# Interleaving the layer-0 normalisation with the adjacency steps, and re-staggering the layer-1 projection, transpose and attention-input pipeline across PE, ACT and DVE

A Trainium2 kernel in raw Bass, reviewed for correctness before it was run.

## The reference

~~~python
import numpy as np
import jax
import jax.numpy as jnp
def _softmax(x, axis=-1):
    return jax.nn.softmax(x, axis=axis)
def _gelu(x):
    return jax.nn.gelu(x, approximate=True)
def _silu(x):
    return jax.nn.silu(x)
def _sigmoid(x):
    return jax.nn.sigmoid(x)
def _layernorm(x, axis=-1, eps=1e-5):
    m = jnp.mean(x, axis=axis, keepdims=True)
    v = jnp.var(x, axis=axis, keepdims=True)
    return (x - m) / jnp.sqrt(v + eps)
def _scatter_add(tgt, idx, src, axis=0):
    return tgt.at[idx].add(src)
def _segment_sum(src, seg, n):
    return jax.ops.segment_sum(src, seg, n)
kernel_name = 'mk_adj_preln_d2_adj_128_79e8d4'
def setup_inputs(seed: int = 0):
    np.random.seed(seed)
    _w = jnp.asarray
    def _rec_inputs():
        import jax
        import jax.numpy as jnp
        _gk = jax.random.key(seed)
        x = -0.0005207 + 1.001 * jax.random.normal(jax.random.fold_in(_gk, 1), (8192, 128), jnp.float32)
        _w = (1.0 + jnp.arange(8192, dtype=jnp.float32)) ** -0.5
        _w = _w / _w.mean()
        _pij = jnp.clip(0.00390625 * _w[:, None] * _w[None, :], 0.0, 1.0)
        _a = jax.random.uniform(jax.random.fold_in(_gk, 2), (8192, 8192)) < _pij
        _a = jnp.logical_or(_a, jnp.eye(8192, dtype=bool))
        _af = _a.astype(jnp.float32)
        _af = _af * jax.random.uniform(jax.random.fold_in(_gk, 3), (8192, 8192), jnp.float32, 0.05, 1)
        adj = _af
        return x, adj
    x, adj = _rec_inputs()
    def _L0_gnn_setup():
        import jax, jax.numpy as jnp
        import numpy as np
        N = 16384
        IN_DIM = 128
        OUT_DIM = 128
        def _message(X, A, W):
            deg = jnp.sum(A, axis=1, keepdims=True)
            A_norm = A / jnp.where(deg > 0, deg, 1.0)
            return A_norm @ X @ W
        key = jax.random.key(seed)
        k1, k2, k3, k4 = jax.random.split(key, 4)
        X = jax.random.normal(k1, (N, IN_DIM), dtype=jnp.float32)
        A = jax.random.uniform(k2, (N, N), dtype=jnp.float32)
        W_in = jax.random.normal(k3, (IN_DIM, OUT_DIM), dtype=jnp.float32) / np.sqrt(IN_DIM)
        W_out = jax.random.normal(k4, (IN_DIM, OUT_DIM), dtype=jnp.float32) / np.sqrt(IN_DIM)
        return {'X': X, 'A': A, 'W_in': W_in, 'W_out': W_out}
    _L0_gnn_all = _L0_gnn_setup()
    _L0_gnn_in = {k: v for k, v in _L0_gnn_all.items() if k in ('W_in', 'W_out', )}
    del _L0_gnn_all
    def _L1_gnn_setup():
        import jax, jax.numpy as jnp
        import numpy as np
        NEG = -9000000000000000.0
        ALPHA = 0.2
        key = jax.random.key(seed)
        k1, k2, k3, k4, k5 = jax.random.split(key, 5)
        N, F_in, F_out = (8192, 128, 128)
        x = jax.random.normal(k1, (N, F_in), dtype=jnp.float32)
        adj = jax.random.randint(k2, (N, N), 0, 2).astype(jnp.float32)
        W = jax.random.normal(k3, (F_in, F_out), dtype=jnp.float32) * (1.0 / np.sqrt(F_in))
        a1 = jax.random.normal(k4, (F_out,), dtype=jnp.float32) * (1.0 / np.sqrt(2 * F_out))
        a2 = jax.random.normal(k5, (F_out,), dtype=jnp.float32) * (1.0 / np.sqrt(2 * F_out))
        a_bias = jnp.zeros((1,), dtype=jnp.float32)
        return {'x': x, 'adj': adj, 'W': W, 'a1': a1, 'a2': a2, 'a_bias': a_bias}
    _L1_gnn_all = _L1_gnn_setup()
    _L1_gnn_in = {k: v for k, v in _L1_gnn_all.items() if k in ('W', 'a1', 'a2', 'a_bias', )}
    del _L1_gnn_all
    return {
        "x": x,
        "adj": adj,
        "L0_gnn_W_in": _L0_gnn_in["W_in"],
        "L0_gnn_W_out": _L0_gnn_in["W_out"],
        "L1_gnn_W": _L1_gnn_in["W"],
        "L1_gnn_a1": _L1_gnn_in["a1"],
        "L1_gnn_a2": _L1_gnn_in["a2"],
        "L1_gnn_a_bias": _L1_gnn_in["a_bias"],
    }
def reference(x, adj, L0_gnn_W_in, L0_gnn_W_out, L1_gnn_W, L1_gnn_a1, L1_gnn_a2, L1_gnn_a_bias):
    import jax
    import jax.numpy as jnp
    def _L0_gnn_ref(X, A, W_in, W_out):
        import jax, jax.numpy as jnp
        import numpy as np
        N = 16384
        IN_DIM = 128
        OUT_DIM = 128
        def _message(X, A, W):
            deg = jnp.sum(A, axis=1, keepdims=True)
            A_norm = A / jnp.where(deg > 0, deg, 1.0)
            return A_norm @ X @ W
        X_in = _message(X, A, W_in)
        X_out = _message(X, A.T, W_out)
        return X_in + X_out
    def _L1_gnn_ref(x, adj, W, a1, a2, a_bias):
        import jax, jax.numpy as jnp
        import numpy as np
        NEG = -9000000000000000.0
        ALPHA = 0.2
        h = x @ W
        s1 = h @ a1
        s2 = h @ a2
        e = jax.nn.leaky_relu(s1[:, None] + s2[None, :] + a_bias[0], negative_slope=ALPHA)
        e = jnp.where(adj > 0, e, NEG)
        attention = jax.nn.softmax(e, axis=1)
        return attention @ h
    h = jnp.maximum(_layernorm(x, axis=-1), 0.0)
    x = x + _L0_gnn_ref(h, adj, L0_gnn_W_in, L0_gnn_W_out)
    h = jnp.maximum(_layernorm(x, axis=-1), 0.0)
    x = x + _L1_gnn_ref(h, adj, L1_gnn_W, L1_gnn_a1, L1_gnn_a2, L1_gnn_a_bias)
    return x
_drawn_inputs = setup_inputs
def setup_inputs(seed=0):
    import zlib
    import numpy as np
    out = dict(_drawn_inputs(seed))
    spreads = {}
    factors = {}
    for name, (base, spread) in spreads.items():
        noise = np.random.default_rng([zlib.crc32(name.encode()), seed]).standard_normal(out[name].shape)
        drawn = base * np.exp(spread * noise) if base else spread * noise
        out[name] = jnp.asarray(drawn.astype(out[name].dtype))
    for name, factor in factors.items():
        out[name] = (out[name] * factor).astype(out[name].dtype)
    return out
~~~

## The kernel before

This version passed the check below.

Parts that the change does not touch are left out, as marked.

~~~python
from contextlib import ExitStack
import concourse.bass as bass
from concourse import mybir
F32 = mybir.dt.float32
F32R = mybir.dt.float32r
U8 = mybir.dt.uint8
ALU = mybir.AluOpType
ACT = mybir.ActivationFunctionType
AX_X = mybir.AxisListType.X
P = 128
EPS = 1e-5
SLOPE = 0.2
CAP = float(2.0 ** 90)
def graph_layers(nc, x, adj, w_in, w_out, w_att, a1, a2, a_bias, out):
    N, D = x.shape
    assert D == P
    NT = N // P
    IT = 4
    ROWS = IT * P
    IB = N // ROWS
    JT = 8
    COLS = JT * P
    CB = N // COLS
    STEPS = CB * IB
    SUB = JT // 2
    LNT = 8
    assert SUB == IT and CB * LNT == NT and IB == 2 * CB
    x_rows = x.rearrange("(c t p) d -> c p t d", p=P, t=LNT)
    adj_v = adj.rearrange("(b t p) (c w) -> b c p t w", t=IT, p=P, w=COLS)
    mask_dram = nc.dram_tensor("mask_scratch", (IB, P, NT, ROWS), U8, kind="Internal").ap()
    out_rows = out.rearrange("(b t p) d -> b p t d", t=IT, p=P)
    with ExitStack() as whole:
        def keep(name, shape, dt=F32):
            return whole.enter_context(nc.sbuf_tensor(name, shape, dt))
        in_sum = keep("in_sum", [P, N])
        out_sum = keep("out_sum", [P, N])
        row_parts = keep("row_parts", [P, NT, CB])
        col_parts = keep("col_parts", [P, NT, IB])
        ident = keep("ident", [P, P])
        eps = keep("eps", [P, 1])
        stats = keep("stats", [P, 2, LNT, 6])
        moments = keep("moments", [P, 2, LNT, 2])
        std = keep("std", [P, 2, LNT])
        rstd0 = keep("rstd0", [P, 2, LNT])
        newton = keep("newton", [P, 2, LNT])
        rstd = keep("rstd", [P, 2, LNT])
        shift = keep("shift", [P, 2, LNT])
        waits_done = whole.enter_context(nc.semaphore("waits_done"))
        def wait_alone(eng, sem, value):
            eng.wait_ge(sem, value)
            eng.sem_inc(waits_done, 1)
        STATS_CHAIN, FACTORS_CHAIN = 1, 5
        def norm_stats(dve, T, q, row_tile, chain, before, stats_ready):
            for t in range(T):
                ins = dve.bn_stats(stats[:, q, t, :], row_tile(t))
            ins.then_inc(chain, 1)
            wait_alone(dve, chain, before + 1)
            for t in range(T):
                ins = dve.bn_aggr(moments[:, q, t, :], stats[:, q, t, :])
            ins.then_inc(stats_ready, 1)
        def norm_factors(dve, T, q, chain, before, factors_ready):
            r0, nt, r = rstd0[:, q, 0:T], newton[:, q, 0:T], rstd[:, q, 0:T]
            dve.reciprocal(r0, std[:, q, 0:T]).then_inc(chain, 1)
            dve.wait_ge(chain, before + 1)
            dve.tensor_tensor(nt, r0, r0, ALU.mult).then_inc(chain, 1)
            dve.wait_ge(chain, before + 2)
            dve.scalar_tensor_tensor(out=nt, in0=moments[:, q, 0:T, 1], scalar=EPS,
                                     in1=nt, op0=ALU.add, op1=ALU.mult).then_inc(chain, 1)
            dve.wait_ge(chain, before + 3)
            dve.tensor_scalar(nt, nt, -0.5, 1.5, ALU.mult, ALU.add).then_inc(chain, 1)
            dve.wait_ge(chain, before + 4)
            dve.tensor_tensor(r, r0, nt, ALU.mult).then_inc(chain, 1)
            dve.wait_ge(chain, before + 5)
            dve.scalar_tensor_tensor(out=shift[:, q, 0:T], in0=moments[:, q, 0:T, 0], scalar=-1.0,
                                     in1=r, op0=ALU.mult, op1=ALU.mult).then_inc(factors_ready, 1)
        with ExitStack() as ctx:
            def sb(name, shape, dt=F32):
                return ctx.enter_context(nc.sbuf_tensor(name, shape, dt))
            def sem(name):
                return ctx.enter_context(nc.semaphore(name))
            h0 = sb("h0", [P, N])
            a_tile = sb("a_tile", [P, 2, IT, COLS])
            lie_hi = sb("lie_hi", [P, 2, COLS], F32R)
            lie_lo = sb("lie_lo", [P, 2, COLS], F32R)
            turn_hi = sb("turn_hi", [P, 2, 2, ROWS], F32R)
            turn_lo = sb("turn_lo", [P, 2, 2, ROWS], F32R)
            mask = sb("mask", [P, 2, JT, ROWS], U8)
            rowh_hi = sb("rowh_hi", [P, 2, ROWS], F32R)
            rowh_lo = sb("rowh_lo", [P, 2, ROWS], F32R)
            colh_hi = sb("colh_hi", [P, COLS], F32R)
            colh_lo = sb("colh_lo", [P, COLS], F32R)
            turned = ctx.enter_context(nc.psum_tensor("turned", [P, 2, 2, ROWS], F32))
            acc_in = ctx.enter_context(nc.psum_tensor("acc_in", [P, 2, ROWS], F32))
            acc_out = ctx.enter_context(nc.psum_tensor("acc_out", [P, 2, COLS // 2], F32))
            TURN_SLOTS = LIE_SLOTS = ACC_SLOTS = 2
            LIE_CREDIT = 2 * SUB
            MASK_CREDIT = 16
            ORDER = [(True, 0), (True, 1), (False, 0), (False, 1), (True, 2), (False, 2), (True, 3), (False, 3)]
            x_loaded = [sem(f"x_loaded{c}") for c in range(CB)]
            a_loaded = [sem(f"a_loaded{i}") for i in range(2)]
            mask_stored = [sem(f"mask_stored{i}") for i in range(2)]
            ident_zero = sem("ident_zero")
            ident_ready = sem("ident_ready")
            eps_ready = sem("eps_ready")
            sum_cleared = sem("sum_cleared")
            ln_chain = sem("ln_chain")
            stats_ready = sem("stats_ready")
            sqrt_done = sem("sqrt_done")
            factors_ready = sem("factors_ready")
            h0_ready = sem("h0_ready")
            rowh_hi_done = sem("rowh_hi_done")
            rowh_ready = sem("rowh_ready")
            colh_hi_done = sem("colh_hi_done")
            colh_ready = sem("colh_ready")
            turned_done = sem("turned_done")
            turn_hi_done = sem("turn_hi_done")
# ... lines 117 to 126 left out
            def _(sp):
# ... lines 128 to 134 left out
                load(1, 0, 1)
                with sp.Fori(1, STEPS // 2) as g:
                    for par in range(2):
                        n = 2 * g + par
# ... lines 139 to 142 left out
                for par in range(2):
                    store_mask(STEPS - 2 + par, IB - 2 + par, CB - 1, par)
                for par in range(2):
                    sp.wait_ge(mask_stored[par], MASK_CREDIT + 16 * (STEPS // 2))
            @block.tensor
            def _(pe):
                def turn(n, u, par):
# ... lines 150 to 155 left out
                    ins.then_inc(turned_done, 1)
                def lying_product(n, u, par, first):
                    pe.wait_ge(lie_ready, SUB * n + u + 1)
                    hi, lo = (h[:, par, bass.ts(u, P)] for h in (rowh_hi, rowh_lo))
                    s = u % 2
                    for i, (h, a) in enumerate(((hi, lie_hi), (hi, lie_lo), (lo, lie_hi))):
                        for half in range(2):
                            ins = pe.matmul(acc_out[:, half, :], h, a[:, s, bass.ts(half, COLS // 2)],
                                            start=(first and u == 0 and i == 0), stop=(i == 2),
                                            skip_group_check=True)
                    ins.then_inc(lie_used, 1)
                def turned_product(n, u, par, c):
# ... lines 168 to 170 left out
                    for k in range(2):
                        hi, lo = (h[:, bass.ts(2 * u + k, P)] for h in (colh_hi, colh_lo))
                        for i, (h, a) in enumerate(((hi, turn_hi), (hi, turn_lo), (lo, turn_hi))):
                            ins = pe.matmul(acc_in[:, par, :], h, a[:, s, k, :],
                                            start=(u == 0 and k == 0 and i == 0),
                                            stop=(u == SUB - 1 and k == 1 and i == 2))
                    ins.then_inc(turn_used, 1)
                def pair(c, p, first):
                    for par in range(2):
                        n = IB * c + 2 * p + par
                        new = first and par == 0
                        pe.wait_ge(a_loaded[par], 16 * ((IB // 2) * c + p + 1))
                        turn(n, 0, par)
# ... lines 184 to 187 left out
                        turn(n, 1, par)
                        lying_product(n, 1, par, False)
                        pe.wait_ge(in_added, n + 1)
                        turned_product(n, 0, par, c)
                        turn(n, 2, par)
                        turned_product(n, 1, par, c)
                        turn(n, 3, par)
                        for u in range(2, SUB):
                            lying_product(n, u, par, False)
                            turned_product(n, u, par, c)
                pe.wait_ge(ident_ready, 1)
                with pe.Fori(0, CB) as c:
                    pair(c, 0, True)
                    with pe.Fori(1, IB // 2) as p:
                        pair(c, p, False)
            @block.scalar
            def _(act):
                for c in range(CB):
                    act.dma_start(out_sum[:, bass.ts(c, LNT * P)].rearrange("p (t d) -> p t d", d=P),
                                  x_rows[c]).then_inc(x_loaded[c], 16)
                def layer_norm(c):
                    act.wait_ge(stats_ready, c + 1)
                    nc.scalar.activation(std[:, 0, :], moments[:, 0, :, 1], ACT.Sqrt, bias=eps[:, 0:1]) \
                        .then_inc(sqrt_done, 1)
                    act.wait_ge(factors_ready, c + 1)
                    for t in range(LNT):
                        at = bass.ds((c * LNT + t) * P, P)
                        ins = nc.scalar.activation(h0[:, at], out_sum[:, at], ACT.Relu,
                                                   bias=shift[:, 0, t:t + 1], scale=rstd[:, 0, t:t + 1])
                    ins.then_inc(h0_ready, 1)
                def pair(c, p):
                    for par in range(2):
                        n = IB * c + 2 * p + par
                        b = 2 * p + par
                        act.wait_ge(a_loaded[par], 16 * ((IB // 2) * c + p + 1))
                        for lying, u in ORDER:
                            m = SUB * n + u
                            s = u % 2
                            if lying:
                                act.wait_ge(lie_used, m + LIE_CREDIT - LIE_SLOTS + 1)
                                nc.scalar.activation(lie_hi[:, s, :], a_tile[:, par, u, :], ACT.Copy,
                                                     accum_out=row_parts[:, b * IT + u, bass.ds(c, 1)]) \
                                    .then_inc(lie_hi_done, 1)
                                continue
                            act.wait_ge(turned_done, m + 1)
                            act.wait_ge(turn_used, m + 1)
                            act.wait_ge(mask_done, m + 1)
                            for k in range(2):
                                ins = nc.scalar.activation(
                                    turn_hi[:, s, k, :], turned[:, s, k, :], ACT.Copy,
                                    accum_out=col_parts[:, c * JT + 2 * u + k, bass.ds(b, 1)])
                            ins.then_inc(turn_hi_done, 1)
                def save_out(c):
                    act.wait_ge(lie_used, LIE_CREDIT + SUB * IB * (c + 1))
                    nc.scalar.copy(out_sum[:, bass.ts(c, COLS)], acc_out[:, :, :].rearrange("p a b -> p (a b)")) \
                        .then_inc(out_saved, 1)
                act.wait_ge(eps_ready, 1)
                layer_norm(0)
                with act.Fori(0, CB - 1) as p:
                    pair(0, p)
                    layer_norm(p + 1)
                pair(0, CB - 1)
                save_out(0)
                with act.Fori(1, CB) as c:
                    with act.Fori(0, IB // 2) as p:
                        pair(c, p)
                    save_out(c)
            @block.vector
            def _(dve):
                dve.memset(eps[:, :], EPS).then_inc(eps_ready, 1)
                dve.sem_inc(turn_ready, TURN_SLOTS)
                dve.sem_inc(in_added, ACC_SLOTS)
                def layer_norm(c):
                    before = (STATS_CHAIN + FACTORS_CHAIN) * c
                    norm_stats(dve, LNT, 0, lambda t: out_sum[:, bass.ds((c * LNT + t) * P, P)],
                               ln_chain, before, stats_ready)
                    dve.wait_ge(sqrt_done, c + 1)
                    norm_factors(dve, LNT, 0, ln_chain, before + STATS_CHAIN, factors_ready)
                def add_in(n, b, par):
                    dve.wait_ge(turn_used, TURN_SLOTS + SUB * (n + 1))
                    rows = in_sum[:, bass.ts(b, ROWS)]
                    dve.tensor_tensor(rows, acc_in[:, par, :], rows, ALU.add).then_inc(in_added, 1)
                def pair(c, p, first=False):
                    for par in range(2):
                        n = IB * c + 2 * p + par
                        for lying, u in ORDER:
                            m = SUB * n + u
                            s = u % 2
                            if lying:
                                dve.wait_ge(lie_hi_done, m + 1)
                                dve.tensor_tensor(lie_lo[:, s, :], a_tile[:, par, u, :],
                                                  lie_hi[:, s, :].bitcast(F32), ALU.subtract).then_inc(lie_ready, 1)
                                continue
                            dve.wait_ge(turn_hi_done, m + 1)
                            dve.tensor_tensor(turn_lo[:, s, :, :].rearrange("p a b -> p (a b)"),
                                              turned[:, s, :, :].rearrange("p a b -> p (a b)"),
                                              turn_hi[:, s, :, :].rearrange("p a b -> p (a b)").bitcast(F32),
                                              ALU.subtract).then_inc(turn_ready, 1)
                            if u == 0:
                                dve.wait_ge(mask_stored[par], MASK_CREDIT + 16 * ((IB // 2) * c + p))
                            dve.tensor_scalar(mask[:, par, 2 * u:2 * u + 2, :].rearrange("p a b -> p (a b)"),
                                              turn_hi[:, s, :, :].rearrange("p a b -> p (a b)").bitcast(F32),
                                              0.0, None, ALU.is_gt).then_inc(mask_done, 1)
                            if u == 1 and not (first and par == 0):
                                add_in(n - 1, (2 * p + par + IB - 1) & (IB - 1), 1 - par)
                dve.wait_ge(x_loaded[0], 16)
                layer_norm(0)
                dve.wait_ge(sum_cleared, 1)
                pair(0, 0, first=True)
                for c in range(1, CB):
                    dve.wait_ge(x_loaded[c], 16)
                layer_norm(1)
                with dve.Fori(1, CB - 1) as p:
                    pair(0, p)
                    wait_alone(dve, h0_ready, p + 1)
                    layer_norm(p + 1)
                pair(0, CB - 1)
                with dve.Fori(1, CB) as c:
                    with dve.Fori(0, IB // 2) as p:
                        pair(c, p)
                add_in(STEPS - 1, IB - 1, 1)
            @block.gpsimd
            def _(pool):
                pool.sem_inc(turn_used, TURN_SLOTS)
                pool.sem_inc(lie_used, LIE_CREDIT)
                pool.sem_inc(mask_done, TURN_SLOTS)
                pool.sem_inc(out_saved, 1)
                for par in range(2):
                    pool.sem_inc(mask_stored[par], MASK_CREDIT)
                nc.gpsimd.memset(ident[:, :], 0.0).then_inc(ident_zero, 1)
                pool.wait_ge(ident_zero, 1)
                nc.gpsimd.affine_select(out=ident[:, :], in_=ident[:, :], compare_op=ALU.not_equal, fill=1.0,
                                        base=0, pattern=[[-1, P]], channel_multiplier=1).then_inc(ident_ready, 1)
                nc.gpsimd.memset(in_sum[:, :], 0.0).then_inc(sum_cleared, 1)
# ... lines 322 to 328 left out
                def split_columns(c):
                    pool.wait_ge(turn_used, TURN_SLOTS + SUB * IB * c)
                    pool.wait_ge(h0_ready, c + 1)
                    for u in range(SUB):
                        at = bass.ts(u, COLS // SUB)
# ... lines 334 to 336 left out
                        nc.gpsimd.tensor_tensor(colh_lo[:, at], h, colh_hi[:, at].bitcast(F32),
                                                ALU.subtract).then_inc(colh_ready, 1)
                pool.wait_ge(h0_ready, 1)
                split_rows(0, 0, 0)
                with pool.Fori(0, CB) as c:
                    split_columns(c)
                    with pool.Fori(0, IB // 2) as p:
                        for par in range(2):
                            n = IB * c + 2 * p + par
                            b = (2 * p + par + 1) & (IB - 1)
                            pool.wait_ge(h0_ready, b // 2 + 1)
                            split_rows(n + 1, b, 1 - par)
        with ExitStack() as ctx:
            def sb(name, shape, dt=F32):
                return ctx.enter_context(nc.sbuf_tensor(name, shape, dt))
            def sem(name):
                return ctx.enter_context(nc.semaphore(name))
            DE = D + 1
            SUBS = NT // 2
            CH = 8
            CHUNKS = NT // CH
            CSUB = CH // 2
# ... lines 359 to 399 left out
            bank = [ctx.enter_context(nc.psum_tensor(f"bank{i}", [P, 512], F32)) for i in range(8)]
            x_loaded = [sem(f"x1_loaded{i}") for i in range(CB)]
            weights_loaded = sem("weights_loaded")
            consts = sem("consts")
# ... lines 404 to 414 left out
            factors_chain = sem("factors_chain")
            stats_ready = sem("stats1_ready")
            sqrt_done = sem("sqrt1_done")
            factors_ready = sem("factors1_ready")
            hn_ready = sem("hn_ready")
            hn_turned = sem("hn_turned")
# ... lines 421 to 443 left out
            R_SLOTS, P_SLOTS = 2, 4
            block = ctx.enter_context(nc.Block("layer1"))
            @block.sync
            def _(sp):
                for c in range(CB):
                    if c == 0:
                        for dst, src in ((win[:, :], w_in), (wout[:, :], w_out), (watt[:, 0:D], w_att),
# ... lines 451 to 453 left out
                            sp.dma_start(dst, src).then_inc(weights_loaded, 16)
                    sp.dma_start(x1[:, bass.ts(c, LNT), :], x_rows[c]).then_inc(x_loaded[c], 16)
                def load_z(c, par):
                    sp.dma_start(z_in[:, par, :], in_sum[:, bass.ts(c, ROWS)]).then_inc(z_loaded[par], 16)
                    sp.dma_start(z_out[:, par, :], out_sum[:, bass.ts(c, ROWS)]).then_inc(z_loaded[par], 16)
                load_z(0, 0)
                load_z(1, 1)
                with sp.Fori(1, IB // 2) as g:
                    for par in range(2):
                        wait_alone(sp, projected, 2 * g + par - 1)
# ... lines 464 to 468 left out
                load_mask(0, 1, 1)
                with sp.Fori(1, IB * CHUNKS // 2) as g:
                    for s in range(2):
                        n = 2 * g + s
# ... lines 473 to 475 left out
            def _(pe):
# ... lines 477 to 479 left out
                pe.wait_ge(a1wide_ready, 1)
                pe.matmul(bank[1][:, 0:P], watt_t[:, :], a1wide[:, :], start=True, stop=True)
                pe.matmul(bank[2][:, 0:1], watt_t[:, :], a2col[:, :], start=True, stop=True).then_inc(wa_done, 1)
                pe.wait_ge(wa_ready, 2)
                def project(c, par):
                    pe.wait_ge(z_loaded[par], 32 * (c // 2 + 1))
                    pe.wait_ge(x1_ready, c + 1)
                    for t in range(IT):
                        pe.matmul(bank[par][:, bass.ts(t, D)], z_in[:, par, bass.ts(t, P)], win[:, :],
                                  start=True, stop=True)
                        ins = pe.matmul(bank[2 + par][:, bass.ts(t, D)], z_out[:, par, bass.ts(t, P)], wout[:, :],
                                        start=True, stop=True)
                    ins.then_inc(projected, 1)
                def turn_hn(c, par):
                    pe.wait_ge(hn_ready, 2 + c + 1)
                    for t in range(IT):
                        ins = pe.transpose(bank[4][:, bass.ts(t, P)], hn[:, par, bass.ts(t, P)], ident[:, :])
                    ins.then_inc(hn_turned, 1)
                def attend_inputs(c, par):
                    pe.wait_ge(hn_t_ready, c + 1)
                    pe.wait_ge(h_saved, c + 1)
                    pe.matmul(bank[5][:, 0:ROWS], wa1[:, :], hn_t[:, par, :], start=True, stop=True)
                    for t in range(IT):
                        ins = pe.matmul(bank[6 + t // 2][:, bass.ts(t % 2, DE)], hn_t[:, par, bass.ts(t, P)],
                                        watt[:, :], start=True, stop=True)
                    ins.then_inc(h_done, 1)
                project(0, 0)
                project(1, 1)
                with pe.Fori(1, IB // 2) as g:
                    for par in range(2):
                        turn_hn(2 * g + par - 2, par)
                        project(2 * g + par, par)
                        attend_inputs(2 * g + par - 2, par)
                for par in range(2):
                    turn_hn(IB - 2 + par, par)
                    attend_inputs(IB - 2 + par, par)
                pe.wait_ge(top_chain, 1)
                pe.transpose(bank[0][0:1, 0:P], top_part[:, :], ident[:, :]).then_inc(top_turned, 1)
                pe.wait_ge(top_chain, 2)
                pe.matmul(bank[1][:, 0:1], ones[0:1, :], top_one[:, :], start=True, stop=True).then_inc(top_spread, 1)
                pe.wait_ge(sum_done, IB + 1)
                for t in range(IT):
                    ins = pe.matmul(bank[2][:, 0:D], mean_w[:, :], h_sum[:, t, 0:D], start=(t == 0), stop=(t == IT - 1))
                ins.then_inc(mean_done, 1)
                pe.wait_ge(mean_saved, 1)
                def chunk(b, ch, s, par, first):
                    for i in range(CSUB):
                        j = ch * CSUB + i
                        k = (s * CSUB + i) % P_SLOTS
                        pe.wait_ge(p_ready, R_SLOTS + b * SUBS + j + 1)
                        for half in range(2):
                            for t in range(IT):
                                ins = pe.matmul(bank[IT * par + t][:, 0:DE], p_tile[:, k, half, bass.ts(t, P)],
                                                hv[:, 2 * j + half, :],
                                                start=(first and i == 0 and half == 0), stop=(i == CSUB - 1 and half == 1),
                                                skip_group_check=True)
                        ins.then_inc(p_used, 1)
                with pe.Fori(0, IB // 2) as g:
                    for par in range(2):
                        b = 2 * g + par
                        pe.wait_ge(acc_free, b + 1)
                        for s in range(2):
                            pe.wait_ge(hv_ready, s + 1)
                            chunk(b, s, s, par, s == 0)
                        with pe.Fori(1, CHUNKS // 2) as cp:
                            for s in range(2):
                                pe.wait_ge(hv_ready, 2 * cp + s + 1)
                                chunk(b, 2 * cp + s, s, par, False)
            @block.scalar
            def _(act):
                act.wait_ge(watt_turned, 1)
                nc.scalar.copy(watt_t[:, :], bank[0][:, 0:D]).then_inc(watt_t_ready, 1)
                act.wait_ge(wa_done, 1)
                nc.scalar.copy(wa1[:, :], bank[1][:, 0:P]).then_inc(wa_ready, 1)
                nc.scalar.copy(watt[:, D:DE], bank[2][:, 0:1]).then_inc(wa_ready, 1)
                def root(c, par):
                    act.wait_ge(stats_ready, c + 1)
                    nc.scalar.activation(std[:, par, 0:IT], moments[:, par, 0:IT, 1], ACT.Sqrt, bias=eps[:, 0:1]) \
                        .then_inc(sqrt_done, 1)
                def normalise(c, par):
                    act.wait_ge(factors_ready, c + 1)
                    for t in range(IT):
                        ins = nc.scalar.activation(hn[:, par, bass.ts(t, P)], x1[:, c * IT + t, :], ACT.Relu,
                                                   bias=shift[:, par, t:t + 1], scale=rstd[:, par, t:t + 1])
                    ins.then_inc(hn_ready, 1)
                def copy_turned(c, par):
                    act.wait_ge(hn_turned, c + 1)
                    nc.scalar.copy(hn_t[:, par, :], bank[4][:, :]).then_inc(hn_t_ready, 1)
                def save(c):
                    act.wait_ge(h_done, c + 1)
                    nc.scalar.copy(in_sum[:, bass.ts(c, ROWS)], bank[5][:, :])
                    for half in range(2):
                        ins = nc.scalar.copy(hv[:, bass.ds(c * IT + 2 * half, 2), :],
                                             bank[6 + half][:, 0:2 * DE].rearrange("p (t d) -> p t d", d=DE))
                    ins.then_inc(h_saved, 1)
                root(0, 0)
                root(1, 1)
                normalise(0, 0)
                with act.Fori(1, IB // 2) as g:
                    for par in range(2):
                        c = 2 * g + par
                        copy_turned(c - 2, par)
                        root(c, par)
                        normalise(c - 1, 1 - par)
                        save(c - 2)
                copy_turned(IB - 2, 0)
                normalise(IB - 1, 1)
                save(IB - 2)
                copy_turned(IB - 1, 1)
                save(IB - 1)
                s2 = hv[:, :, D]
                act.wait_ge(top_chain, 6)
                nc.scalar.activation(w_col[:, :], s2, ACT.Exp, bias=w_bias[:, 0:1], scale=1 - SLOPE).then_inc(w_ready, 1)
                nc.scalar.activation(v_col[:, :], s2, ACT.Exp, bias=v_bias[:, 0:1], scale=SLOPE).then_inc(v_ready, 1)
                def c_of(b, par):
                    nc.scalar.activation(c_row[:, par, :], in_sum[:, bass.ts(b, ROWS)], ACT.Exp,
                                         bias=c_bias[:, 0:1], scale=1 - SLOPE).then_inc(c_raw, 1)
                def chunk(b, ch, s, par):
                    for i in range(CSUB):
                        j = ch * CSUB + i
                        act.wait_ge(p_ready, b * SUBS + j + 1)
                        for half in range(2):
                            ins = nc.scalar.activation(r_tile[:, i % 2, half, :], c_row[:, par, :], ACT.Relu,
                                                       bias=minus1[:, 0:1], scale=w_col[:, bass.ds(2 * j + half, 1)])
                        ins.then_inc(r_ready, 1)
                c_of(0, 0)
                act.wait_ge(w_ready, 1)
                with act.Fori(0, IB // 2) as g:
                    for par in range(2):
                        b = 2 * g + par
                        act.wait_ge(c_ready, b + 1)
                        chunk(b, 0, 0, par)
                        c_of((b + 1) & (IB - 1), 1 - par)
                        with act.Fori(1, CHUNKS) as ch:
                            chunk(b, ch, 0, par)
            @block.vector
            def _(dve):
# ... lines 617 to 626 left out
                dve.wait_ge(weights_loaded, 96)
                dve.tensor_scalar(a1wide[:, :], ones[:, :], a1col[:, 0:1], None, ALU.mult).then_inc(a1wide_ready, 1)
                dve.tensor_reduce(degree[:, 0, :], row_parts[:, :, :], AX_X, ALU.add)
                dve.tensor_reduce(degree[:, 1, :], col_parts[:, :, :], AX_X, ALU.add).then_inc(deg_chain, 1)
                dve.wait_ge(deg_chain, 1)
                dve.tensor_scalar(positive[:, :, :], degree[:, :, :], 0.0, None, ALU.is_gt).then_inc(deg_chain, 1)
                dve.wait_ge(deg_chain, 2)
                dve.tensor_tensor(guarded[:, :, :], degree[:, :, :], positive[:, :, :], ALU.mult).then_inc(deg_chain, 1)
# ... lines 635 to 642 left out
                def residual(c, par):
# ... lines 644 to 657 left out
                    wait_alone(dve, x1_ready, 2 + c + 1)
                    norm_stats(dve, IT, par, lambda t: x1[:, c * IT + t, :], stats_chain, c, stats_ready)
                def factors(c, par):
                    dve.wait_ge(hn_ready, c + 1)
                    dve.wait_ge(sqrt_done, c + 1)
                    norm_factors(dve, IT, par, factors_chain, FACTORS_CHAIN * c, factors_ready)
                for c in range(CB):
                    dve.wait_ge(x_loaded[c], 16)
                residual(0, 0)
                residual(1, 1)
                factors(0, 0)
                with dve.Fori(1, IB // 2) as g:
                    for par in range(2):
                        c = 2 * g + par
# ... lines 672 to 680 left out
                dve.wait_ge(top_chain, 3)
                dve.tensor_scalar(w_bias[:, :], top[:, :], SLOPE - 1, None, ALU.mult)
                dve.tensor_scalar(v_bias[:, :], top[:, :], -SLOPE, None, ALU.mult).then_inc(top_chain, 1)
                dve.tensor_tensor(top_b[:, :], top[:, :], bias[:, :], ALU.add).then_inc(top_chain, 1)
                dve.wait_ge(top_chain, 5)
                dve.tensor_scalar(c_bias[:, :], top_b[:, :], 1 - SLOPE, None, ALU.mult).then_inc(top_chain, 1)
                dve.wait_ge(mean_done, 1)
                dve.tensor_copy(h_mean[:, :], bank[2][:, 0:D]).then_inc(mean_saved, 1)
                def cap(b, par):
                    dve.wait_ge(c_raw, b + 1)
                    dve.tensor_scalar(c_row[:, par, :], c_row[:, par, :], CAP, None, ALU.min).then_inc(c_ready, 1)
                def chunk(b, ch, s):
                    for i in range(CSUB):
# ... lines 694 to 701 left out
                EVAC = 3
                def finish(b, par):
                    dve.wait_ge(p_used, P_SLOTS + SUBS * (b + 1))
                    for t in range(IT):
                        ins = dve.tensor_scalar(empty[:, t:t + 1], bank[IT * par + t][:, D:DE], 0.0, None, ALU.is_equal)
                    ins.then_inc(evac_chain, 1)
                    dve.wait_ge(evac_chain, EVAC * b + 1)
# ... lines 709 to 724 left out
                    ins.then_inc(y_ready, 1)
                def row_block(g, par, first):
                    b = 2 * g + par
                    for s in range(2):
                        dve.wait_ge(m_loaded[s], 16 * (b * CHUNKS // 2 + 1))
                        chunk(b, s, s)
                    cap(b + 1, 1 - par)
                    if not first:
                        finish(b - 1, 1 - par)
                    with dve.Fori(1, CHUNKS // 2) as cp:
                        for s in range(2):
                            dve.wait_ge(m_loaded[s], 16 * (b * CHUNKS // 2 + cp + 1))
                            chunk(b, 2 * cp + s, s)
                dve.wait_ge(mean_saved, 1)
                cap(0, 0)
                row_block(0, 0, True)
                row_block(0, 1, False)
                with dve.Fori(1, IB // 2) as g:
# ... lines 743 to 772 left out
_INS = ["x", "adj", "L0_gnn_W_in", "L0_gnn_W_out", "L1_gnn_W", "L1_gnn_a1", "L1_gnn_a2", "L1_gnn_a_bias"]
def kernel(**inputs):
# ... lines 775 to 780 left out
    for name in _INS:
        a = _np.ascontiguousarray(inputs[name])
        arrays[f"in_{name}_dram"] = a
        args.append(nc.dram_tensor(f"in_{name}_dram", a.shape, _mybir.dt.from_np(a.dtype), kind="ExternalInput").ap())
    out = nc.dram_tensor("out_0_dram", inputs["x"].shape, _mybir.dt.float32, kind="ExternalOutput").ap()
# ... lines 786 to 789 left out
~~~

## The change

The change removes stalls around the two layer norms. In layer 0 the statistics, square root, factors and normalised tiles of block p+1 are spread through the items of `pair(0, p)` instead of running in one lump after it. In layer 1 the PE projects block c before it attends to block c-3 and transposes block c-2. ACT trails by one more block to match. The head and tail of each pipeline are peeled by hand around loops that now start at g = 2.

~~~diff
--- before.py
+++ after.py
@@ -94,8 +94,10 @@
             acc_out = ctx.enter_context(nc.psum_tensor("acc_out", [P, 2, COLS // 2], F32))
             TURN_SLOTS = LIE_SLOTS = ACC_SLOTS = 2
             LIE_CREDIT = 2 * SUB
             MASK_CREDIT = 16
+            NORM_STATS, NORM_ROOT, NORM_FACTORS = (0, 1), (0, 3), (0, 4)
+            NORM_TILES = {(0, 5): (0, 1), (0, 6): (2, 3), (0, 7): (4, 5), (1, 0): (6, 7)}
             ORDER = [(True, 0), (True, 1), (False, 0), (False, 1), (True, 2), (False, 2), (True, 3), (False, 3)]
             x_loaded = [sem(f"x_loaded{c}") for c in range(CB)]
             a_loaded = [sem(f"a_loaded{i}") for i in range(2)]
             mask_stored = [sem(f"mask_stored{i}") for i in range(2)]
@@ -204,24 +206,30 @@
             def _(act):
                 for c in range(CB):
                     act.dma_start(out_sum[:, bass.ts(c, LNT * P)].rearrange("p (t d) -> p t d", d=P),
                                   x_rows[c]).then_inc(x_loaded[c], 16)
-                def layer_norm(c):
+                def root(c):
                     act.wait_ge(stats_ready, c + 1)
                     nc.scalar.activation(std[:, 0, :], moments[:, 0, :, 1], ACT.Sqrt, bias=eps[:, 0:1]) \
                         .then_inc(sqrt_done, 1)
+                def normalise(c, tiles):
                     act.wait_ge(factors_ready, c + 1)
-                    for t in range(LNT):
+                    for t in tiles:
                         at = bass.ds((c * LNT + t) * P, P)
                         ins = nc.scalar.activation(h0[:, at], out_sum[:, at], ACT.Relu,
                                                    bias=shift[:, 0, t:t + 1], scale=rstd[:, 0, t:t + 1])
-                    ins.then_inc(h0_ready, 1)
-                def pair(c, p):
+                    if LNT - 1 in tiles:
+                        ins.then_inc(h0_ready, 1)
+                def pair(c, p, norm=None):
                     for par in range(2):
                         n = IB * c + 2 * p + par
                         b = 2 * p + par
                         act.wait_ge(a_loaded[par], 16 * ((IB // 2) * c + p + 1))
-                        for lying, u in ORDER:
+                        for item, (lying, u) in enumerate(ORDER):
+                            if norm is not None and (par, item) == NORM_ROOT:
+                                root(norm)
+                            if norm is not None and (par, item) in NORM_TILES:
+                                normalise(norm, NORM_TILES[par, item])
                             m = SUB * n + u
                             s = u % 2
                             if lying:
                                 act.wait_ge(lie_used, m + LIE_CREDIT - LIE_SLOTS + 1)
@@ -241,12 +249,12 @@
                     act.wait_ge(lie_used, LIE_CREDIT + SUB * IB * (c + 1))
                     nc.scalar.copy(out_sum[:, bass.ts(c, COLS)], acc_out[:, :, :].rearrange("p a b -> p (a b)")) \
                         .then_inc(out_saved, 1)
                 act.wait_ge(eps_ready, 1)
-                layer_norm(0)
+                root(0)
+                normalise(0, range(LNT))
                 with act.Fori(0, CB - 1) as p:
-                    pair(0, p)
-                    layer_norm(p + 1)
+                    pair(0, p, p + 1)
                 pair(0, CB - 1)
                 save_out(0)
                 with act.Fori(1, CB) as c:
                     with act.Fori(0, IB // 2) as p:
@@ -256,22 +264,28 @@
             def _(dve):
                 dve.memset(eps[:, :], EPS).then_inc(eps_ready, 1)
                 dve.sem_inc(turn_ready, TURN_SLOTS)
                 dve.sem_inc(in_added, ACC_SLOTS)
-                def layer_norm(c):
-                    before = (STATS_CHAIN + FACTORS_CHAIN) * c
+                def layer_stats(c):
                     norm_stats(dve, LNT, 0, lambda t: out_sum[:, bass.ds((c * LNT + t) * P, P)],
-                               ln_chain, before, stats_ready)
+                               ln_chain, (STATS_CHAIN + FACTORS_CHAIN) * c, stats_ready)
+                def layer_factors(c):
                     dve.wait_ge(sqrt_done, c + 1)
-                    norm_factors(dve, LNT, 0, ln_chain, before + STATS_CHAIN, factors_ready)
+                    norm_factors(dve, LNT, 0, ln_chain, (STATS_CHAIN + FACTORS_CHAIN) * c + STATS_CHAIN,
+                                 factors_ready)
                 def add_in(n, b, par):
                     dve.wait_ge(turn_used, TURN_SLOTS + SUB * (n + 1))
                     rows = in_sum[:, bass.ts(b, ROWS)]
                     dve.tensor_tensor(rows, acc_in[:, par, :], rows, ALU.add).then_inc(in_added, 1)
-                def pair(c, p, first=False):
+                def pair(c, p, norm=None, first=False):
                     for par in range(2):
                         n = IB * c + 2 * p + par
-                        for lying, u in ORDER:
+                        for item, (lying, u) in enumerate(ORDER):
+                            if norm is not None and (par, item) == NORM_STATS:
+                                layer_stats(norm)
+                            if norm is not None and (par, item) == NORM_FACTORS:
+                                dve.wait_ge(h0_ready, norm)
+                                layer_factors(norm)
                             m = SUB * n + u
                             s = u % 2
                             if lying:
                                 dve.wait_ge(lie_hi_done, m + 1)
@@ -290,18 +304,17 @@
                                               0.0, None, ALU.is_gt).then_inc(mask_done, 1)
                             if u == 1 and not (first and par == 0):
                                 add_in(n - 1, (2 * p + par + IB - 1) & (IB - 1), 1 - par)
                 dve.wait_ge(x_loaded[0], 16)
-                layer_norm(0)
+                layer_stats(0)
+                layer_factors(0)
                 dve.wait_ge(sum_cleared, 1)
-                pair(0, 0, first=True)
-                for c in range(1, CB):
+                dve.wait_ge(x_loaded[1], 16)
+                pair(0, 0, norm=1, first=True)
+                for c in range(2, CB):
                     dve.wait_ge(x_loaded[c], 16)
-                layer_norm(1)
                 with dve.Fori(1, CB - 1) as p:
-                    pair(0, p)
-                    wait_alone(dve, h0_ready, p + 1)
-                    layer_norm(p + 1)
+                    pair(0, p, norm=p + 1)
                 pair(0, CB - 1)
                 with dve.Fori(1, CB) as c:
                     with dve.Fori(0, IB // 2) as p:
                         pair(c, p)
@@ -504,16 +517,23 @@
                                         watt[:, :], start=True, stop=True)
                     ins.then_inc(h_done, 1)
                 project(0, 0)
                 project(1, 1)
-                with pe.Fori(1, IB // 2) as g:
-                    for par in range(2):
-                        turn_hn(2 * g + par - 2, par)
-                        project(2 * g + par, par)
-                        attend_inputs(2 * g + par - 2, par)
-                for par in range(2):
-                    turn_hn(IB - 2 + par, par)
-                    attend_inputs(IB - 2 + par, par)
+                project(2, 0)
+                turn_hn(0, 0)
+                project(3, 1)
+                attend_inputs(0, 0)
+                turn_hn(1, 1)
+                with pe.Fori(2, IB // 2) as g:
+                    for par in range(2):
+                        c = 2 * g + par
+                        project(c, par)
+                        attend_inputs(c - 3, 1 - par)
+                        turn_hn(c - 2, par)
+                for c in range(IB - 3, IB):
+                    attend_inputs(c, c % 2)
+                    if c + 1 < IB:
+                        turn_hn(c + 1, (c + 1) % 2)
                 pe.wait_ge(top_chain, 1)
                 pe.transpose(bank[0][0:1, 0:P], top_part[:, :], ident[:, :]).then_inc(top_turned, 1)
                 pe.wait_ge(top_chain, 2)
                 pe.matmul(bank[1][:, 0:1], ones[0:1, :], top_one[:, :], start=True, stop=True).then_inc(top_spread, 1)
@@ -574,20 +594,25 @@
                     ins.then_inc(h_saved, 1)
                 root(0, 0)
                 root(1, 1)
                 normalise(0, 0)
-                with act.Fori(1, IB // 2) as g:
+                root(2, 0)
+                normalise(1, 1)
+                copy_turned(0, 0)
+                root(3, 1)
+                normalise(2, 0)
+                save(0)
+                with act.Fori(2, IB // 2) as g:
                     for par in range(2):
                         c = 2 * g + par
-                        copy_turned(c - 2, par)
+                        copy_turned(c - 3, 1 - par)
                         root(c, par)
                         normalise(c - 1, 1 - par)
-                        save(c - 2)
-                copy_turned(IB - 2, 0)
+                        save(c - 3)
                 normalise(IB - 1, 1)
-                save(IB - 2)
-                copy_turned(IB - 1, 1)
-                save(IB - 1)
+                for c in range(IB - 3, IB):
+                    copy_turned(c, c % 2)
+                    save(c)
                 s2 = hv[:, :, D]
                 act.wait_ge(top_chain, 6)
                 nc.scalar.activation(w_col[:, :], s2, ACT.Exp, bias=w_bias[:, 0:1], scale=1 - SLOPE).then_inc(w_ready, 1)
                 nc.scalar.activation(v_col[:, :], s2, ACT.Exp, bias=v_bias[:, 0:1], scale=SLOPE).then_inc(v_ready, 1)
~~~

## The check

The check is the build for the chip, then a run in the instruction-level simulator with its race detector on. The run must end, and the outputs must be finite and agree with the reference within bounds. The ways it can end:

A. it passes
B. a data race: two accesses to the same memory (SBUF, PSUM or DRAM) that nothing orders, a PSUM bank conflict among them
C. a semaphore race: a wait that different increments can meet, or an increment or clear that is not ordered with a wait and can change what the wait sees
D. deadlock or hang: instructions wait on each other for ever, whether the build finds the cycle, the simulator stops, or the run times out
E. NaN or inf turns up in an output or on the way
F. wrong values: finite, but they differ from the reference by more than the check allows
G. a read of memory that was never written or still holds another tile's data, or an access out of bounds
H. the build refuses the kernel: no space, an operand or instruction that the hardware rules do not allow, or a check of the builder such as low-precision accumulation
I. the chip stops the program with an error

## The review, before the run

Sizes: N = 8192, IB = 16, CB = 8, SUB = 4. In layer 1, `hn` and `hn_t` have two slots chosen by block parity.

**Layer 0**
- x tiles: `x_loaded[1]` is waited before `pair(0, 0, norm=1, first=True)`, and blocks 2 to 7 before the loop that uses them. Safe.
- `stats` and `moments`: `layer_stats(p+1)` runs at item 1 of par 0. `root(p)` finished reading `moments`, because `layer_factors(p)` waited on `sqrt_done`. The last factor op of p is ordered through `normalise(p)` and the `lie_hi_done` wait of item 0. Safe.
- `rstd`, `shift`: `dve.wait_ge(h0_ready, norm)` with norm = p+1 means blocks 0 to p are normalised before the overwrite. Safe.
- `std`: `root(p+1)` waits for statistics that follow `layer_factors(p)` on DVE. Safe.
- Counts: `ln_chain` still gets six increments per block. `h0_ready` gets one, from the group holding tile 7.
- Cycles: ACT item 3 needs DVE item 1, which needs ACT item 0. ACT item 5 needs the DVE factors at item 4, which need ACT items 2 and 3. The `add_in` at DVE item 3 needs only PE work of step n-1. Rows of pair p+1 need `h0_ready` p+2, now given earlier, at (1, 0) of pair p. No cycle.
- Two register waits before `reciprocal` already occur in layer 1's `factors`.

**Layer 1 order**
- PE: project 0, 1, 2, turn 0, project 3, attend 0, turn 1. Then for c = 4..15: project c, attend c-3, turn c-2. The tail is attend 13, turn 14, attend 14, turn 15, attend 15. Every block occurs once with the right parity.
- ACT: the loop is copy c-3, root c, normalise c-1, save c-3. The tail is normalise 15, then copy and save 13, 14, 15.
- bank[4]: turn c-2 follows attend c-3, which waits `hn_t_ready` for copy c-3. Safe, tail included.
- `hn_t`: copy c-3 follows save c-4, so attend c-5 is done. Safe.
- banks 5 to 7: `h_saved` still guards them. Banks 0 to 3: `x1_ready` guards them.
- Waits: project c needs residual c-2, root c needs project c (issued before attend c-3), and attend c-3 needs save c-4. No deadlock. `in_sum` block c is rewritten only after project c read its copy.

**The `hn` slots, least trusted**

`normalise(c)` overwrites the slot that `turn_hn(c-2)` reads. Its own wait, `act.wait_ge(factors_ready, c + 1)`, is not on a semaphore that the PE raises. The direct guard is an earlier `copy_turned` in ACT order, which waits on `hn_turned`.

The old loop ran copy c-1 before normalise c, one block more than needed. The new loop runs copy c-2 before normalise c, which is exactly enough: normalise 2 follows copy 0, normalise 3 follows copy 1, and normalise 14 follows copy 12.

In the tail, `normalise(IB - 1, 1)` stands before the loop containing `copy_turned(13, 1)`. When normalise 15 writes `hn[:, 1, :]`, ACT has only seen `hn_turned >= 13`, meaning turns 0 to 12. The reader of that slot is `turn_hn(13, 1)`.

Other paths do not close the gap:
- save 12 waits `h_done >= 13`, posted by attend 12, which PE issues just before turn 13.
- `factors(15)` waits `hn_ready >= 16`. With the two credits implied by `turn_hn`'s `2 + c + 1`, that means normalise 13 is done, which is the producer of the data and not its reader.
- root 15 and residual 15 depend on project 15, also before turn 13.

The hidden residual body would have to wait on the PE transposes to help, and x1 rows are not a reused slot. So the ACT write and the PE read are unordered. Three save copies probably make turn 13 finish first in practice, so values would likely be right, but a detector of unordered accesses should report it. Moving `copy_turned(13, 1)` ahead of normalise 15 would restore the loop's order.

Shapes, dtypes and numerics are unchanged.

A 14%, B 77%, C 2%, D 3%, E 0%, F 1%, G 1%, H 2%, I 0%.

Forecast: B.

## The result

The version failed with a data race.

~~~text
RaceCondition: Single-core race (core 0)
WRITE(hn) without proper synchronization with prior op READ(hn) which is PE instruction #10489, but this WRITE is only synchronized with PE instructions through #10488.
Prior Instruction I-2331 :  PE Matmult wait:S[hn_ready]>=R[PE_tmp_2310] out=[dt.float32@bank4_set:[[512, 128], [1, 128]]] in=[dt.float32@ident_set:[[128, 128], [1, 128]], dt.float32@hn_set+512:[[1024, 128], [1, 128]]] start_tensor_calc=True stop_tensor_calc=True is_transpose=True tile_size=(128, 128) tile_position=(0, 0) 
Current Instruction I-3297 : ACT Activation wait:S[factors1_ready]>=16 out=[dt.float32@hn_set+512:[[1024, 128], [1, 128]]] in=[dt.float32@x1_set+7680:[[8192, 128], [1, 128]], dt.float32@shift_set+8:[[16, 128], [1, 1]], dt.float32@rstd_set+8:[[16, 128], [1, 1]], 0] func=ActivationFunctionType.Relu 
~~~

## The repair

A later version passed the same check. Against the failing version:

~~~diff
--- before.py
+++ after.py
@@ -602,21 +602,22 @@
                 normalise(2, 0)
                 save(0)
                 with act.Fori(2, IB // 2) as g:
                     for par in range(2):
                         c = 2 * g + par
                         copy_turned(c - 3, 1 - par)
                         root(c, par)
                         normalise(c - 1, 1 - par)
                         save(c - 3)
-                normalise(IB - 1, 1)
                 for c in range(IB - 3, IB):
                     copy_turned(c, c % 2)
+                    if c == IB - 3:
+                        normalise(IB - 1, 1)
                     save(c)
                 s2 = hv[:, :, D]
                 act.wait_ge(top_chain, 6)
                 nc.scalar.activation(w_col[:, :], s2, ACT.Exp, bias=w_bias[:, 0:1], scale=1 - SLOPE).then_inc(w_ready, 1)
                 nc.scalar.activation(v_col[:, :], s2, ACT.Exp, bias=v_bias[:, 0:1], scale=SLOPE).then_inc(v_ready, 1)
                 def c_of(b, par):
                     nc.scalar.activation(c_row[:, par, :], in_sum[:, bass.ts(b, ROWS)], ACT.Exp,
                                          bias=c_bias[:, 0:1], scale=1 - SLOPE).then_inc(c_raw, 1)
                 def chunk(b, ch, s, par):
~~~

## Why

**The fault.** `hn` has two slots, chosen by block parity. `normalise(c, par)` on ACT writes slot `par`, and `turn_hn(c, par)` on PE reads it. Before block c is written, the transposes of block c-2 must have finished.

`normalise` carries no direct wait for that. Its only wait is `act.wait_ge(factors_ready, c + 1)`. A direct ordering comes from a `copy_turned` that stands earlier in ACT's stream and waits `act.wait_ge(hn_turned, c + 1)`.

The old loop ran copy c-1 before normalise c, and the old tail kept that with `copy_turned(IB - 2, 0)` ahead of `normalise(IB - 1, 1)`. The new loop runs `copy_turned(c - 3, 1 - par)` before `normalise(c - 1, 1 - par)`. That is copy c-2 before normalise c, with no block to spare. The new tail puts `normalise(IB - 1, 1)` ahead of the `for c in range(IB - 3, IB):` loop. Normalise 15 should follow copy 13, but copy 13 is the first statement of that loop.

**Reading the message.** The write is at `hn_set+512`. The row is 1024 elements, so this is slot 1, tile 0. Its input is `x1_set+7680`, which is 60 × 128, so c * IT + t = 60 and c = 15. The wait `factors1_ready` >= 16 agrees.

The read is a transpose of `hn_set+512` into the start of `bank4`, so it is tile 0 of an odd block. Its wait value sits in a register, which points to the `Fori` body: the peeled `turn_hn(1, 1)` and turn 15 have constant block numbers. The loop turns odd blocks 3 to 13. Copy 12 waited for `hn_turned` >= 13, which orders turns 0 to 12, so only turn 13 remains.

In the last trip (g = 7, par = 1) PE runs project 15, attend 12, turn 13. ACT runs copy 12, root 15, normalise 14, save 12, and then normalise 15. Save 12 waits `h_done` >= 13, which the last matmul of attend 12 posts. The next PE instruction is the first transpose of turn 13. That fits "only synchronized with PE instructions through #10488" against #10489. ACT's knowledge of PE ends one instruction short.

**The repair.** It removes the early `normalise(IB - 1, 1)` and runs it under `if c == IB - 3:`, directly after `copy_turned(13, 1)`. That copy waits `hn_turned` >= 14, which the last transpose of turn 13 posts. All four tiles of slot 1 have then been read before ACT writes the slot.

This is a cure, not a way of quieting the detector: a real semaphore edge now separates the last read from the write. It adds no cycle. Copy 13 needs turn 13, turn 13 needs normalise 13, and none of these needs normalise 15. Turn 15, which does need it, comes later on PE. The repaired version passed.

The diff holds nothing but this move. The layer-0 interleaving, the new PE order and the shifted ACT loop are untouched, so none of them had to change for the check to pass.

**Not settled.** The message gives no times, and it does not show whether turn 13 had already read the whole slot when ACT wrote. It names only tile 0. Tiles 1 to 3 lack the same ordering by the code, but no message for them is shown.

## On a chip

It could do harm: the Trainium skill's "Trainium Architecture — The Big Picture" says the engines run in parallel, synchronise only through semaphores, and that unsynchronised access to the same memory is a real hazard. If ACT won, transposes of block 13 would read block 15's normalised rows, giving wrong values, and nothing in the kernel would report it. By the code, ACT makes the three copies of `save(12)` first, so turn 13 would probably win; neither outcome was run on a chip.

## The review in hindsight

The review was right about the letter, the buffer and the exact pair: normalise 15 against turn 13. The deciding step was to ask which `copy_turned` precedes each `normalise`, rather than to trust `factors_ready`. It found a margin of one extra block in the old loop and none in the new one, and then tested the tail against that.

It also closed the other paths by number. In particular it noted that save 12 reaches only as far as attend 12, which PE issues just before turn 13; that is the boundary between #10488 and #10489. It left one path open, through the residual body that is not printed, and the tool's statement that ACT is synchronised only through #10488 closes it.

The fix it proposed, copy 13 ahead of normalise 15, is the order the repaired version uses. No real flaw shows in the part that decided the result.

## What to carry to other kernels

When a software pipeline is deepened by a stage, list for every two-slot buffer the reader that must finish before each write and the wait that proves it. A wait that belongs to another operation in the stream, as `copy_turned` did for `normalise`, can be just enough in the loop, with no block to spare, and then fail in a hand-peeled tail. Check the peeled head and tail block by block with real numbers, since a correct loop body says nothing about them. A wait on the PE instruction just before the reader does not cover the reader.
